# A change to a kernel

A Trainium2 kernel in raw Bass. Each change is traced through the code before it is run; then its result is given, and at the end why.

## The kernel

This version passes the check below. Parts that the changes do not touch are left out, as marked.

~~~python
import concourse.bass as bass
from concourse import mybir
from contextlib import ExitStack
def gnn_ffn_kernel(nc, x, src, dst, W1_l, b1, W1_r, W2_l, b2, W2_r, wr, br, F1, fb1, F2, fb2, out):
    fp32, f32r = mybir.dt.float32, mybir.dt.float32r
    i32, u32 = mybir.dt.int32, mybir.dt.uint32
    ALU, ACT, AX = mybir.AluOpType, mybir.ActivationFunctionType, mybir.AxisListType
    ds = bass.ds
    N, D = x.shape
    E = dst.shape[0]
    H = F1.shape[1]
    P = 128
    KD, KH = D // P, H // P
    R, TN = 125, 4
    GN = R * TN
    NG = N // GN
    NE, TE, EC = 100, 5, P
    NT = N // NE
    NC = N // R
    EPS = 1e-5
# ... lines 21 to 28 stand in the diff
    rec = nc.dram_tensor("edge_records", [2 * E + 2 * EC, 4], fp32).ap()
    h_dram = nc.dram_tensor("hidden", [N, D], fp32).ap()
# ... lines 31 to 36 stand in the diff
        def sb(name, shape, dt=fp32):
            return ctx.enter_context(nc.sbuf_tensor("sb_" + name, shape, dt))
        def sems(prefix, names):
            return {n: ctx.enter_context(nc.semaphore(prefix + n)) for n in names.split()}
        ident, ones = sb("ident", [P, P]), sb("ones", [P, P])
        ones_r = sb("ones_r", [2, P], f32r)
        iota_n, tile_base = sb("iota_n", [P, GN]), sb("tile_base", [P, NT])
        tri = sb("tri", [R, R])
        col_rank = sb("col_rank", [R, NC])
        lane = sb("lane", [R, 2])
# ... lines 47 to 50 left out
        w_hi = {n: sb(n + "_hi", [P, KD, D], f32r) for n in convs}
        w_lo = {n: sb(n + "_lo", [P, KD, D], f32r) for n in convs}
# ... lines 53 to 64 left out
        X, XN = sb("X", [P, 2, TN, D]), sb("XN", [P, 2, TN, D])
        G, GB = sb("G", [P, 2, TE, D]), sb("GB", [P, 2, TE, D])
        O = sb("O", [R, 2, TN, D])
        S = sb("S", [P, 2, TE, NE])
        idx = sb("idx", [P, 2, TE], u32)
# ... lines 70 to 73 left out
        U = sb("U", [P, 4 * 2 * KD * GN], f32r)
        part = 2 * KD * GN
        XTH, XTL, ATH, ATL = (U[:, n * part:(n + 1) * part].rearrange("p (s k n) -> p s k n", s=2, k=KD)
                              for n in range(4))
        HTH, HTL = (U[:, n * KH * GN:(n + 1) * KH * GN].rearrange("p (h n) -> p h n", h=KH) for n in range(2))
        CTH, CTL = sb("CTH", [P, KD, GN], f32r), sb("CTL", [P, KD, GN], f32r)
        GL = sb("GL", [P, 2, GN])
        BG, X2, YO = X[0:R], XN[0:R], G[0:R, :, 0:TN, :]
# ... lines 82 to 93 stand in the diff
        blk_last_i, blk_last = sb("blk_last_i", [1, R], i32), sb("blk_last", [1, R])
        near_i, near = sb("near_i", [R, 2], i32), sb("near", [R, 2])
        thr, blk_f, blk_cnt, lo_f = (sb(n, [R, TN]) for n in ("thr", "blk_f", "blk_cnt", "lo_f"))
        blk_u, lo_i = sb("blk_u", [R, TN], u32), sb("lo_i", [R, TN], i32)
        CH_MAX = -(-E // EC)
# ... lines 99 to 101 left out
        fix_start, fix_chunks, fix_before = (sb(n, [1, NG], i32) for n in ("fix_start", "fix_chunks", "fix_before"))
        fix_list, fix_num = sb("fix_list", [1, NG], i32), sb("fix_num", [1, 1], i32)
        place, place_col = sb("place", [1, NG]), sb("place_col", [NG, 1])
        fix_rec = sb("fix_rec", [EC, 4])
        fix_sums = stage[:, 0:(KD + 1) * GN].rearrange("p (d n) -> p d n", d=KD + 1)
        WIDE = NC + 1
        def wides(t, n, dt=fp32):
            flat = t[0:R].rearrange("p s k d -> p (s k d)")
# ... lines 110 to 124 stand in the diff
        def rows_of(t, g):
            return t.rearrange("(g k p) d -> g p k d", k=TN, p=R)[ds(g, 1)].rearrange("g p k d -> (g p) k d")
        def operand(e, n):
            own = (n < KD) == (e is b)
            return own, n % KD, n % KD + (0 if own else KD)
        dst_blk, src_blk = (t.rearrange("(p j) -> p j", p=R) for t in (dst, src))
        dst_i, src_i = wx[0].bitcast(i32), wx[1].bitcast(i32)
        flat = "p k n -> p (k n)"
        weights = [(w, KD, stage[:, n * KD * D:(n + 1) * KD * D], w_hi[c], w_lo[c])
                   for n, (c, w) in enumerate(zip(convs, (W1_l, W1_r, W2_l, W2_r)))]
        weights += [(F1, KD, stage[:, :], f1_hi, f1_lo), (F2, KH, stage[:, :], f2_hi, f2_lo)]
        @block.sync
        def _(sp):
            sp.dma_start(dst_i, dst_blk).then_inc(q["dst_in"], 16)
            sp.dma_start(src_i, src_blk).then_inc(q["src_in"], 16)
            sp.wait_ge(q["near_set"], 1)
            sp.dma_start(near_i[1:R, 0:1], dst_blk[0:R - 1, EB - 1:EB]).then_inc(q["near_in"], 16)
# ... lines 142 to 161 stand in the diff
                if not first:
                    sp.wait_ge(a["xn"], g - 1)
                sp.dma_start(X[0:R, s], rows_of(x, g)).then_inc(a[f"x{s}"], 16)
            def load_records(g, s4):
                _, starts = nc.values_load_multi_w_load_instructions(lo_row[0:1, ds(TE * g, TE)], engines=[mybir.EngineType.SP],
                                                                     min_val=0, max_val=E)
                for j, start in enumerate(starts):
                    sp.dma_start(edge_tab[:, ds(TE * g + j, 1), :].rearrange("p a w -> p (a w)"),
                                 rec[ds(start, EC), :]).then_inc(a[f"rec{s4}"], 16)
# ... lines 171 to 193 left out
            def repair(f, second):
                sp.wait_ge(q["fix_ok"], 1)
                num = sp.value_load(fix_num[0:1, 0:1], min_val=0, max_val=NG)
                with sp.If(num > 0):
                    with sp.Fori(0, num) as k:
# ... lines 199 to 202 left out
                        sp.dma_start(X[0:R, 0], rows_of(x, g)).then_inc(f["rows"], 16)
                        sp.dma_start(XN[0:R, 0], rows_of(h_dram if second else x, g)).then_inc(f["rows"], 16)
                        with sp.Fori(0, chunks) as j:
                            sp.wait_ge(f["free"], before + j + 1)
                            sp.dma_start(fix_rec[:, :], rec[ds(start + EC * j, EC), :]).then_inc(f["rec"], 16)
# ... lines 208 to 210 left out
                        sp.sem_inc(f["landed"], 1)
                sp.sem_inc(f["done"], 1)
# ... lines 213 to 217 left out
            def load_xb(g, s, first):
# ... lines 219 to 221 left out
                sp.dma_start(X[0:R, s], rows_of(x, g)).then_inc(b[f"x{s}"], 16)
# ... lines 223 to 240 left out
                if g - 1 < NG:
                    load_xb(g - 1, (g - 1) % 2, False)
            for s in range(2):
                sp.wait_ge(b[f"st{s}"], 16 * (NG // 2))
            repair(fb, True)
# ... lines 246 to 251 stand in the diff
            def wait_apart(done, count):
                pool.wait_ge(done, count)
                gp.tensor_tensor(pool_scrap[:, :], ones[0:1, 0:1], ones[0:1, 0:1], ALU.mult)
            def iota(t, pattern, base, mult):
                return gp.iota(t, pattern, base=base, channel_multiplier=mult, allow_small_or_imprecise_dtypes=True)
            gp.memset(ident[:, :], 0.0)
            gp.memset(tri[:, :], 1.0).then_inc(q["pool_step"], 1)
            pool.wait_ge(q["pool_step"], 1)
            gp.affine_select(out=ident[:, :], in_=ident[:, :], compare_op=ALU.not_equal, fill=1.0, base=0,
# ... lines 261 to 269 left out
            iota(lane[:, 1:2], [[0, 1]], NC, NC).then_inc(q["pool_const"], 1)
            for n, t in enumerate((b1, b2, fb2)):
                gp.dma_start(bias_in[:, n, :], t.rearrange("(a d) -> a d", a=1).broadcast_to([2, D])).then_inc(q["bias_ld"], 16)
            gp.dma_start(fb1_col[:, :], fb1.rearrange("(h p) -> p h", p=P)).then_inc(q["bias_ld"], 16)
            gp.dma_start(wr_row[:, :], wr.rearrange("d a -> a d").broadcast_to([R, D])).then_inc(q["bias_ld"], 16)
            gp.dma_start(br_col[:, :], br.rearrange("(a d) -> a d", a=1).broadcast_to([R, 1])).then_inc(q["bias_ld"], 16)
            pool.wait_ge(q["blk_idx"], 1)
            for k in range(TN):
                gp.indirect_dma_start(out=wg[k].bitcast(i32), out_offset=None, in_=dst_blk,
                                      in_offset=bass.IndirectOffsetOnAxis(ap=blk_u[:, k:k + 1], axis=0),
                                      bounds_check=R - 1, oob_is_err=False).then_inc(q["row_in"], 16)
            def fetch(out_t, table, offsets, done):
                for j in range(offsets.shape[1]):
                    gp.indirect_dma_start(out=out_t[:, j], out_offset=None, in_=table,
                                          in_offset=bass.IndirectOffsetOnAxis(ap=offsets[:, j:j + 1], axis=0),
                                          bounds_check=N - 1, oob_is_err=False).then_inc(done, 16)
            def edge_sources(g, s, done):
                gp.tensor_copy(idx[:, s, :], edge_tab[:, ds(TE * g, TE), 0].bitcast(i32)).then_inc(done, 1)
                wait_apart(done, g + 1)
# ... lines 289 to 300 left out
            def repair(f, second):
                pool.wait_ge(q["fix_ok"], 1)
                num = pool.value_load(fix_num[0:1, 0:1], min_val=0, max_val=NG)
                with pool.If(num > 0):
                    with pool.Fori(0, num) as k:
# ... lines 306 to 308 left out
                        with pool.Fori(0, chunks) as j:
                            pool.wait_ge(f["rec"], 16 * (before + j) + 16)
                            pool.sem_inc(q["waited"], 1)
                            gp.tensor_copy(idx[:, 0, 0:1], fix_rec[:, 0:1].bitcast(i32)).then_inc(f["idx"], 1)
                            pool.wait_ge(f["idx"], before + j + 1)
                            pool.sem_inc(q["waited"], 1)
                            fetch((GB if second else G)[:, 0], h_dram if second else x, idx[:, 0, 0:1], q["fix_ga"])
                            pool.wait_ge(q["fix_ga"], 16)
                            gp.inc_swdge_sem([q["fix_ga"]], [16], mode="sub")
                            pool.sem_inc(f["in"], 1)
                pool.wait_ge(f["done"], 1)
# ... lines 320 to 322 left out
            def gather_h(g, s, first):
                if not first:
                    pool.wait_ge(b["A"], 2 * g - 2)
                edge_sources(g, s, b["idx"])
                fetch(GB[:, s], h_dram, idx[:, s], b[f"ga{s}"])
            for g in range(4):
                gather_h(g, g % 2, g < 2)
            with pool.Fori(2, NG // 2) as i:
# ... lines 331 to 338 stand in the diff
                gp.tensor_copy(iq[:, s, :], q_tab[:, ds(TN * n, TN)]).then_inc(c["idx"], 1)
                wait_apart(c["idx"], n + 1)
                fetch(SG[:, s], stat_dram, iq[:, s], c[f"g{s}"])
                fetch(BG[:, s], out, ig[:, s], c[f"g{s}"])
            def store_selected(done, s):
                pool.wait_ge(c["y"], 2 * done)
                gp.tensor_copy(isc[:, s, :], n_tab[:, ds(TN * done - TN, TN)]).then_inc(c["sidx"], 1)
                wait_apart(c["sidx"], done)
                for k in range(TN):
# ... lines 348 to 364 stand in the diff
                pool.wait_ge(c[f"sc{s}"], 16 * TN * octs)
        @block.vector
        def _(dve):
            v = nc.vector
            taken = {}
            def after(ins, on):
                taken[on.name] = taken.get(on.name, 0) + 1
                ins.then_inc(on, 1)
                dve.wait_ge(on, taken[on.name])
            def weight_low(n):
                _, _, at, hi, lo = weights[n]
                dve.wait_ge(q["w_hi"], n + 1)
                after(v.tensor_tensor(lo[:, :, :].rearrange(flat), at, hi[:, :, :].rearrange(flat).bitcast(fp32),
                                      ALU.subtract), q["w_lo"])
            st = q["dve_step"]
            v.memset(edge_tab[:, 0, :], 0.0)
            v.memset(MV[:, :, :, :], 0.0)
            v.memset(SG[:, :, :, :], 0.0)
            v.memset(eps_col[:, :], EPS)
            v.memset(pad_rec[:, :], 0.0)
# ... lines 385 to 390 stand in the diff
            dve.wait_ge(q["dst_in"], 16)
            v.tensor_copy(dst_f, dst_i)
            dve.wait_ge(q["near_in"], 48)
            v.tensor_copy(blk_last[:, :], blk_last_i[:, :]).then_inc(q["blk_last_ok"], 1)
            after(v.tensor_copy(near[:, :], near_i[:, :]), st)
            v.tensor_tensor(goes_on[:, 1:EB], dst_f[:, 1:EB], dst_f[:, 0:EB - 1], ALU.is_equal)
            v.tensor_tensor(goes_on[:, 0:1], dst_f[:, 0:1], near[:, 0:1], ALU.is_equal)
            after(v.tensor_tensor(goes_on[:, EB:EB + 1], dst_f[:, EB - 1:EB], near[:, 1:2], ALU.is_equal), st)
# ... lines 399 to 407 left out
            after(v.tensor_copy(run_end[:, 2:3], to_end[:, 0:1]), q["ends"])
            dve.wait_ge(q["pool_const"], 1)
            dve.wait_ge(q["blk_all"], 1)
            for k in range(TN):
                v.tensor_scalar(wgb[k][:, 0:R], banks[0][0:R, 0:R], thr[:, k:k + 1], 0.0, ALU.is_lt, ALU.add,
                                accum_out=blk_f[:, k:k + 1])
            after(v.memset(carry_row[:, :, :], 0.0), st)
            after(v.tensor_copy(blk_u[:, :], blk_f[:, :]), q["blk_idx"])
            weight_low(0)
            dve.wait_ge(q["ends_in"], 16)
# ... lines 418 to 421 left out
            after(v.tensor_copy(carry_row[:, 1, 0:R - 1], scan_row[:, 1, 1:R]), q["carries"])
            dve.wait_ge(q["bias_ld"], 16 * 6)
# ... lines 424 to 431 left out
            dve.wait_ge(q["carry_ld"], 16)
# ... lines 433 to 438 left out
            dve.wait_ge(q["src_in"], 16)
            after(v.tensor_copy(stat[:, :, 0].bitcast(i32), src_i), q["rec_done"])
            dve.wait_ge(q["row_in"], 16 * TN)
            for k in range(TN):
                v.tensor_scalar(wgb[k], wg[k].bitcast(i32), thr[:, k:k + 1], 0.0, ALU.is_lt, ALU.add,
                                accum_out=blk_cnt[:, k:k + 1])
            after(v.tensor_copy(lane_cnt[:, :], ones[0:R, 0:1]), st)
            after(v.scalar_tensor_tensor(lo_f[:, :], blk_f[:, :], float(EB), blk_cnt[:, :], ALU.mult, ALU.add), st)
            after(v.tensor_copy(lo_i[:, :], lo_f[:, :]), q["lo_done"])
            weight_low(len(convs))
            dve.wait_ge(q["lo_in"], 16)
            flag, first, number, chunk_f, listed, until, key = (t[:, :] for t in grp)
# ... lines 451 to 470 left out
            after(v.tensor_tensor(place[:, :], key, flag, ALU.mult), q["place"])
            v.tensor_tensor(number, until, listed, ALU.subtract)
            dve.wait_ge(q["listed"], 1)
            after(v.tensor_copy(place_col[:, :], banks[1][0:NG, 0:1]), st)
            after(v.tensor_scalar(place_at, iota_n[0:NG, 1:NG + 1], place_col[:, 0:1], None, ALU.is_equal), q["place"])
            v.tensor_copy(fix_before[:, :], number)
            v.tensor_copy(fix_num[:, :], fix_sum[:, :])
            dve.wait_ge(q["listed"], 2)
            after(v.tensor_scalar(fix_list[:, :], banks[2][0:1, 0:NG], float(-N), 0.0, ALU.add, ALU.max), st)
            dve.sem_inc(q["fix_ok"], 1)
            for f in (fa, fb):
                dve.sem_inc(f["free"], 1)
            weight_low(len(convs) + 1)
            def low_parts(g, s, e, blocks):
                for n in blocks:
                    own, d, bank = operand(e, n)
                    hi, lo = (XTH, XTL) if own else (ATH, ATL)
                    dve.wait_ge(e["hi"], 2 * KD * g + n + 1)
                    v.tensor_tensor(lo[:, s, d, :], banks[bank][:, 0:GN], hi[:, s, d, :].bitcast(fp32),
                                    ALU.subtract).then_inc(e["lo"], 1)
            def edge_ends(g, s, e, first):
                if not first:
                    dve.wait_ge(e["A"], KD * (g - 1))
                v.scalar_tensor_tensor(S[:, s], iota_n[:, :].rearrange("p (j n) -> p j n", j=TE), tile_base[:, ds(TE * g, 1)],
                                       edge_tab[:, ds(TE * g, TE), 1:2].broadcast_to([P, TE, NE]),
                                       ALU.add, ALU.is_equal).then_inc(e["S"], 1)
            def stats_a(g, s, turn):
# ... lines 498 to 506 left out
                for k in range(TN + TE):
                    rows = R if k < TN else P
# ... lines 509 to 538 left out
            def counted(on, base, per):
                n = [0]
                def step_(ins):
# ... lines 542 to 545 left out
                    dve.sem_inc(q["waited"], 1)
                return step_, n
            def repair(f, second):
                CHUNK_STEPS, ROW_STEPS = (4 if second else 7), (21 if second else 13)
                dve.wait_ge(q["fix_ok"], 1)
                num = dve.value_load(fix_num[0:1, 0:1], min_val=0, max_val=NG)
                with dve.If(num > 0):
                    with dve.Fori(0, num) as k:
# ... lines 554 to 558 left out
                        with dve.Fori(0, chunks) as j:
                            chunk, n = counted(f["step"], CHUNK_STEPS * (before + j), CHUNK_STEPS)
                            dve.wait_ge(f["in"], before + j + 1)
                            dve.sem_inc(q["waited"], 1)
# ... lines 563 to 570 left out
                            v.tensor_scalar(S[:, 0].rearrange("p k n -> p (k n)"), iota_n[:, :], edge_at[:, 0, 0:1], None,
                                            ALU.is_equal).then_inc(f["op"], 1)
# ... lines 573 to 575 left out
                            dve.sem_inc(f["free"], 1)
# ... lines 577 to 583 left out
                        dve.wait_ge(f["rows"], 32 * k + 32)
                        dve.sem_inc(q["waited"], 1)
# ... lines 586 to 594 left out
                        if not second:
# ... lines 596 to 599 left out
                            last.then_inc(f["row_in"], 1)
                        else:
                            dve.sem_inc(f["row_in"], 1)
# ... lines 603 to 608 left out
                        last.then_inc(f["lo"], 1)
                        dve.wait_ge(f["D"], k + 1)
                        for m in range(TN // 2):
                            rows = (X[0:R, 0] if second else O[:, 0])[:, 2 * m:2 * m + 2, :].rearrange("p k d -> p (k d)")
# ... lines 613 to 629 left out
            def x1_b(g, s, turn):
                dve.wait_ge(b["D"], g + 1)
                dve.wait_ge(b[f"x{s}"], 16 * (turn + 1))
                for m in range(TN // 2):
                    rows = X[0:R, s, 2 * m:2 * m + 2, :].rearrange("p k d -> p (k d)")
# ... lines 635 to 658 left out
            def router_b(g, s):
# ... lines 660 to 671 left out
                v.tensor_scalar(stat[:, ds(TN * g, TN), 2], wdot[:, s, :], br_col[:, 0:1], None, ALU.add).then_inc(b["tab"], 1)
# ... lines 673 to 682 left out
            dve.wait_ge(fa["done"], 1)
# ... lines 684 to 694 left out
            dve.wait_ge(b["base"], NG)
            repair(fb, True)
            dve.wait_ge(fb["done"], 1)
            dve.wait_ge(b["tab"], NG)
            cs = c["step"]
# ... lines 700 to 705 stand in the diff
            after(v.tensor_scalar(half_i, bits, 16, None, ALU.logical_shift_right), cs)
            after(v.tensor_copy(hi, half_i), cs)
            after(v.tensor_scalar(half_i, bits, 2 ** HALF_BITS - 1, None, ALU.bitwise_and), cs)
            after(v.tensor_copy(lo, half_i), cs)
            after(v.tensor_scalar(scrap, stat[:, :, 1], 1.0, None, ALU.add), cs)
            after(v.reciprocal(rank, scrap), cs)
            v.memset(stat[:, :, 3], 0.0)
            after(v.tensor_tensor(stat[:, :, 1], stat[:, :, 1], rank, ALU.mult), c["stat_done"])
            def search(data, level):
# ... lines 715 to 717 left out
                with dve.Fori(0, DIGITS // 2) as i:
                    for m in range(2):
                        n = 2 * i + (DIGITS * level + m)
                        for j in range(3):
                            last = v.tensor_scalar(wg[3 + j], data, trial[:, j:j + 1], 0.0, ALU.is_ge, ALU.add,
                                                   accum_out=lane_cnt3[:, j:j + 1])
                        last.then_inc(c["counted"], 1)
                        v.tensor_scalar(steps[1 - m][:, :], steps[m][:, :], 0.25, None, ALU.mult)
                        dve.wait_ge(c["total"], n + 1)
                        v.tensor_scalar(reach[:, :], banks[0][0:R, 0:3], float(KSEL), 0.0, ALU.is_ge, ALU.add,
                                        accum_out=digit[:, :]).then_inc(c["cand"], 1)
                        dve.wait_ge(c["cand"], 3 * n + 1)
                        v.scalar_tensor_tensor(found[:, :], digit[:, :], steps[m][:, 0:1], found[:, :], ALU.mult,
                                               ALU.add).then_inc(c["cand"], 1)
                        dve.wait_ge(c["cand"], 3 * n + 2)
                        v.tensor_scalar(trial[:, :], steps[1 - m][:, :], found[:, 0:1], None, ALU.add).then_inc(c["cand"], 1)
                        dve.wait_ge(c["cand"], 3 * n + 3)
            search(hi, 0)
            v.tensor_scalar(above, hi, found[:, 0:1], None, ALU.is_gt)
            after(v.tensor_scalar(equal, hi, found[:, 0:1], None, ALU.is_equal), cs)
            after(v.scalar_tensor_tensor(rank, lo, 1.0, equal, ALU.add, ALU.mult), cs)
            after(v.scalar_tensor_tensor(upto, above, float(2 ** (HALF_BITS + 1)), rank, ALU.mult, ALU.add), cs)
# ... lines 740 to 747 stand in the diff
            after(v.tensor_copy(rank, banks[1][0:R, 0:NC]), cs)
            after(v.tensor_tensor_scan(upto, scrap, col_sum, 0.0, ALU.mult, ALU.add), cs)
# ... lines 750 to 763 stand in the diff
                v.tensor_scalar(m8far[:, :], m8[:, :], 0.0, FAR, ALU.is_equal, ALU.mult)
                v.match_replace(key, m8[:, :], key, 0.0).then_inc(c["max8"], 1)
                dve.wait_ge(c["max8"], 2 * m + 2)
                v.tensor_scalar(n_tab[:, ds(OCT * m, OCT)], m8[:, :], float(-R), lane[:, 0:1], ALU.mult, ALU.add)
# ... lines 768 to 773 stand in the diff
                    dve.wait_ge(c["T"], KD * (n - 1))
                for k in range(TN):
                    last = v.tensor_scalar(X2[:, s, k, :], BG[:, s, k, :], SG[:, s, k, 0:1], SG[:, s, k, 1:2],
                                           ALU.subtract, ALU.mult)
                last.then_inc(c["x2"], 1)
            def low_c(n):
                for d in range(KD):
                    dve.wait_ge(c["hiT"], KD * n + d + 1)
                    v.tensor_tensor(CTL[:, d, :], banks[d][:, 0:GN], CTH[:, d, :].bitcast(fp32), ALU.subtract).then_inc(c["loT"], 1)
            def hidden_c(n, first):
                for h in range(KH):
# ... lines 785 to 789 left out
                    v.tensor_tensor(HTL[:, h, :], GL[:, h % 2, :], HTH[:, h, :].bitcast(fp32), ALU.subtract).then_inc(c["hlo"], 1)
            def result_c(n, s, turn, first, m):
# ... lines 792 to 794 left out
                for k in (2 * m, 2 * m + 1):
                    last = v.scalar_tensor_tensor(YO[:, s, k, :], banks[6 + m][0:R, (k % 2) * D:(k % 2) * D + D],
                                                  SG[:, s, k, 2:3], BG[:, s, k, :], ALU.mult, ALU.add)
                last.then_inc(c["y"], 1)
            def turn_c(n, s, turn, first):
                hidden_c(n, first and s == 0)
                norm_c(n + 1, 1 - s, turn + s, first and s == 0)
                result_c(n, s, turn, first, 0)
# ... lines 803 to 815 stand in the diff
        def _(act):
            s_ = nc.scalar
            def high_parts(g, s, e, first, blocks):
                for n in blocks:
                    own, d, bank = operand(e, n)
# ... lines 821 to 823 left out
                    s_.activation((XTH if own else ATH)[:, s, d, :], banks[bank][:, 0:GN], ACT.Copy).then_inc(e["hi"], 1)
# ... lines 825 to 850 left out
            def load_weight(n):
                w, k, at, _, _ = weights[n]
                if n >= len(convs):
                    act.wait_ge(q["w_lo"], n)
                act.dma_start(at.rearrange("p (k n) -> p k n", k=k), w.rearrange("(k p) n -> p k n", p=P)).then_inc(q["w_ld"], 16)
            for n in range(len(convs)):
                load_weight(n)
            for n, (_, _, at, hi, _) in enumerate(weights):
                if n >= len(convs):
                    load_weight(n)
                    act.wait_ge(q["w_ld"], 16 * (n + 1))
                else:
                    act.wait_ge(q["w_ld"], 16 * len(convs))
                s_.activation(hi[:, :, :].rearrange(flat), at, ACT.Copy).then_inc(q["w_hi"], 1)
# ... lines 865 to 887 left out
            def repair(f, second):
                act.wait_ge(q["fix_ok"], 1)
# ... lines 890 to 902 left out
                act.wait_ge(f["done"], 1)
# ... lines 904 to 928 left out
            with act.Fori(2, NG // 2 - 1) as i:
                turn_b(2 * i, 0, i, 4)
                turn_b(2 * i + 1, 1, i, 4)
            turn_b(NG - 2, 0, NG // 2 - 1, 4)
            turn_b(NG - 1, 1, NG // 2 - 1, 4, True)
            for s in range(2):
# ... lines 935 to 941 stand in the diff
                    if not first and d == 0:
                        act.wait_ge(c["h1"], KH * n)
                    s_.activation(CTH[:, d, :], banks[d][:, 0:GN], ACT.Copy).then_inc(c["hiT"], 1)
            def turn_c(n, first):
                for h in range(KH):
                    act.wait_ge(c["h1"], KH * n + h + 1)
                    if not first or h >= 2:
                        act.wait_ge(c["hlo"], KH * n + h - 1)
                    s_.activation(GL[:, h % 2, :], banks[2 + h % 4][:, 0:GN], ACT.Gelu_apprx_tanh,
                                  bias=fb1_col[:, h:h + 1]).then_inc(c["gelu"], 1)
                high_c(n + 1, False)
# ... lines 953 to 959 left out
        def _(pe):
            t = nc.tensor
            pe.wait_ge(q["blk_last_ok"], 1)
            pe.wait_ge(q["pool_const"], 1)
            t.matmul(banks[0][0:R, 0:R], ones[0:1, 0:R], blk_last[:, :], start=True, stop=True).then_inc(q["blk_all"], 1)
            pe.wait_ge(q["place"], 1)
            t.matmul(banks[1][0:NG, 0:1], place[:, :], ones[0:1, 0:1], start=True, stop=True).then_inc(q["listed"], 1)
            pe.wait_ge(q["place"], 2)
            t.matmul(banks[2][0:1, 0:NG], lane[0:NG, 0:1], place_at, start=True, stop=True).then_inc(q["listed"], 1)
            pe.wait_ge(q["w_lo"], len(convs))
# ... lines 970 to 973 left out
            def transposes(rows, done):
                for d in range(KD):
                    for k in range(TN):
                        last = t.transpose(banks[d][:, R * k:R * k + R], rows[0:R, k, P * d:P * d + P], ident[0:R, 0:R])
                    last.then_inc(done, 1)
            def neighbours(edges, s, done):
                for d in range(KD):
# ... lines 981 to 983 left out
                    last.then_inc(done, 1)
            def dense(s, bias, wl, wr_, done):
                for k in range(TN):
                    o = banks[4 + 2 * s + k // 2][0:R, (k % 2) * D:(k % 2) * D + D]
                    t.matmul(o, ones_r[:, 0:R], bias_r[:, bias, :], start=True, stop=False)
                    for d in range(KD):
                        at = slice(R * k, R * k + R)
                        three(o, XTH[:, s, d, at], XTL[:, s, d, at], w_hi[wr_][:, d, :], w_lo[wr_][:, d, :], False)
                        last = three(o, ATH[:, s, d, at], ATL[:, s, d, at], w_hi[wl][:, d, :], w_lo[wl][:, d, :], d == KD - 1)
                last.then_inc(done, 1)
            def inputs_a(g, s, first):
                pe.wait_ge(a["gn"], g + 1)
                pe.wait_ge(a["S"], g + 1)
                if not first:
                    pe.wait_ge(a["lo"], 2 * KD * g - KD)
                neighbours(GB[:, s], s, a["A"])
                pe.wait_ge(a["xn"], g + 1)
                if not first:
                    pe.wait_ge(a["lo"], 2 * KD * g)
                transposes(XN[:, s], a["T"])
            def outputs_a(g, s, first):
                pe.wait_ge(a["lo"], 2 * KD * (g + 1))
# ... lines 1006 to 1019 left out
            def inputs_b(g, s, turn, first):
                pe.wait_ge(b[f"h{s}"], 16 * (turn + 1))
                if not first:
                    pe.wait_ge(b["lo"], 2 * KD * g - KD)
# ... lines 1024 to 1026 left out
                if not first:
                    pe.wait_ge(b["lo"], 2 * KD * g)
                neighbours(GB[:, s], s, b["A"])
            def outputs_b(g, s, first):
                pe.wait_ge(b["lo"], 2 * KD * (g + 1))
# ... lines 1032 to 1034 left out
            def repair(f, second):
                pe.wait_ge(q["fix_ok"], 1)
                num = pe.value_load(fix_num[0:1, 0:1], min_val=0, max_val=NG)
                with pe.If(num > 0):
                    with pe.Fori(0, num) as k:
# ... lines 1040 to 1042 left out
                        with pe.Fori(0, chunks) as j:
                            pe.wait_ge(f["op"], before + j + 1)
                            for d in range(KD + 1):
                                rows = GB[:, 0, 0, P * d:P * d + P] if d < KD else ones[:, :]
# ... lines 1047 to 1049 left out
                        pe.wait_ge(f["row_in"], k + 1)
                        transposes(XN[:, 0], f["T"])
                        pe.wait_ge(f["lo"], k + 1)
                        dense(0, int(second), "w2l" if second else "w1l", "w2r" if second else "w1r", f["D"])
                pe.wait_ge(f["done"], 1)
# ... lines 1055 to 1066 left out
            outputs_b(NG - 1, 1, False)
            pe.wait_ge(b["x1s"], NG)
            repair(fb, True)
            for level in range(2):
                with pe.Fori(0, DIGITS) as i:
# ... lines 1072 to 1086 stand in the diff
                    pe.wait_ge(c["loT"], KD * n)
                transposes(X2[:, s], c["T"])
            def turn_c(n, s, first):
                pe.wait_ge(c["loT"], KD * (n + 1))
                for h in range(KH):
                    if not first or h >= 4:
                        pe.wait_ge(c["gelu"], KH * n + h - 3)
                    o = banks[2 + h % 4][:, 0:GN]
                    for d in range(KD):
                        at = slice(P * h, P * h + P)
                        t.matmul(o, f1_hi[:, d, at], CTH[:, d, :], start=(d == 0), stop=False)
                        t.matmul(o, f1_hi[:, d, at], CTL[:, d, :], start=False, stop=False)
                        last = t.matmul(o, f1_lo[:, d, at], CTH[:, d, :], start=False, stop=(d == KD - 1))
                    last.then_inc(c["h1"], 1)
                for k in range(TN):
                    if k == TN - 1:
                        rows_c(n + 1, 1 - s, False)
                    if not first and k % 2 == 0:
                        pe.wait_ge(c["y"], 2 * n - 1 + k // 2)
                    o = banks[6 + k // 2][0:R, (k % 2) * D:(k % 2) * D + D]
                    t.matmul(o, ones_r[:, 0:R], bias_r[:, 2, :], start=True, stop=False)
                    for h in range(KH):
                        if k == 0:
                            pe.wait_ge(c["hlo"], KH * n + h + 1)
                        at = slice(R * k, R * k + R)
                        last = three(o, HTH[:, h, at], HTL[:, h, at], f2_hi[:, h, :], f2_lo[:, h, :], h == KH - 1)
                    if k % 2:
                        last.then_inc(c["m2a" if k == 1 else "m2b"], 1)
# ... lines 1115 to 1137 left out
~~~

## The check

Each version is built for the chip and then run in the instruction-level simulator with its race detector on. The run must end, and the outputs must be finite and agree with the reference within bounds. A version can fail by a data race, a semaphore race, a deadlock, NaN or inf, wrong values, a read of memory that it has not written, or a refusal by the build. The simulator fills memory that was never written with NaN and refuses most reads of bytes that still belong to an earlier tile.

## Change 1, to the kernel above

~~~diff
--- before.py
+++ after.py
@@ -21,8 +21,12 @@
     KSEL = N // 2 - 1
     EB = E // R
     OCT = 8
-    OCT_MAX = NC // OCT
-    OCT_MIN = -(-KSEL // (R * OCT))
+    MAIN_OCTS = -(-KSEL // (R * OCT))
+    MAIN = MAIN_OCTS * OCT
+    REST_OCTS = -(-(KSEL // NC + 1) * (NC - MAIN) // (R * OCT))
+    OVER_OCTS = 4
+    OVER = OVER_OCTS * OCT
+    OVER_MAX = -(-(NC - MAIN) // OVER)
     FAR = 1.0e6
     HALF_BITS = 16
     DIGITS = HALF_BITS // 2
@@ -31,6 +35,7 @@
     ends_dram = nc.dram_tensor("run_ends", [5, R], fp32).ap()
     carry_dram = nc.dram_tensor("run_carries", [2, R], fp32).ap()
     lo_dram = nc.dram_tensor("tile_starts", [NT], i32).ap()
+    rest_dram = nc.dram_tensor("rest_rows", [(REST_OCTS + 1) * OCT * R, 2], i32).ap()
     stat_dram = nc.dram_tensor("row_stats", [N, 4], fp32).ap()
     ctx = ExitStack()
     with ctx:
@@ -82,12 +87,15 @@
         SG = sb("SG", [R, 2, TN, 4])
         ig, iq, isc = (sb(n, [R, 2, TN], u32) for n in ("ig", "iq", "isc"))
         m8, m8far = sb("m8", [R, OCT]), sb("m8far", [R, OCT])
-        n_tab, q_tab = sb("n_tab", [R, (OCT_MAX + 1) * OCT], u32), sb("q_tab", [R, (OCT_MAX + 1) * OCT], u32)
+        n_tab, q_tab = (sb(n, [R, (MAIN_OCTS + REST_OCTS + 1) * OCT], u32) for n in ("n_tab", "q_tab"))
+        over_rows, over_at = sb("over_rows", [R, OVER, 2], u32), sb("over_at", [R, OVER], u32)
+        over_cnt, over_first = sb("over_cnt", [R, 1]), sb("over_first", [R, 1])
         found, digit, lane_cnt, need = (sb(n, [R, 1]) for n in ("found", "digit", "lane_cnt", "need"))
         trial, reach, lane_cnt3 = (sb(n, [R, 3]) for n in ("trial", "reach", "lane_cnt3"))
         steps = [sb(f"steps{n}", [R, 3]) for n in range(2)]
-        lane_max = sb("lane_max", [1, 1])
-        oct_f, oct_i, oct_n = sb("oct_f", [1, 1]), sb("oct_i", [1, 1], i32), sb("oct_n", [1, 1], i32)
+        lane_max, oct_f, over_f = (sb(n, [1, 1]) for n in ("lane_max", "oct_f", "over_f"))
+        rest_f, steps_f = sb("rest_f", [1, REST_OCTS]), sb("steps_f", [1, OVER_MAX])
+        oct_n, over_n = sb("oct_n", [1, 1], i32), sb("over_n", [1, 1], i32)
         run_end = sb("run_end", [R, 5])
         run_row, carry_row, scan_row = sb("run_row", [1, 5, R]), sb("carry_row", [1, 2, R]), sb("scan_row", [1, 2, R])
         carry_in = sb("carry_in", [R, 2])
@@ -110,15 +118,16 @@
             return [flat[:, i * WIDE:i * WIDE + NC] for i in range(n)]
         wx, wxn, wg, wgb = wides(X, 5), wides(XN, 5), wides(G, 6), wides(GB, 6)
         place_at = GB[0:NG].rearrange("p s k d -> p (s k d)")[:, 0:NG]
+        no_row = wgb[5].bitcast(i32)
         goes_on = XN[0:R].rearrange("p s k d -> p (s k d)")[:, 0:WIDE]
         banks = [ctx.enter_context(nc.psum_tensor(f"ps_{i}", [P, 512], fp32)) for i in range(8)]
-        q = sems("q_", "dst_in src_in near_in pool_step pool_const bias_ld w_ld w_hi w_lo ends ends_out ends_in carries "
-                       "fix_ok fix_ga place listed carries_out carry_ld blk_last_ok blk_all blk_idx row_in lo_done lo_out lo_in rec_done rec_out dve_step near_set waited")
+        q = sems("q_", "dst_in src_in near_in pool_step pool_const bias_ld w_ld w_hi w_lo ends dram_out ends_in carries "
+                       "rest_set rest_out fix_ok fix_ga place listed carry_ld blk_last_ok blk_all blk_idx row_in lo_done lo_in rec_done rec_out dve_step near_set waited")
         a = sems("a_", "x0 x1 rec0 rec1 rec2 rec3 st0 st1 ga0 ga1 idx stats aggr sqrt rstd nmr nme xn gn S T A D hi lo h")
         fix_names = "done free rec idx in step aggr sqrt op sums rows row_step row_aggr row_sqrt row_in T lo D res st landed"
         fa, fb = sems("fa_", fix_names), sems("fb_", fix_names)
         b = sems("b_", "h0 h1 x0 x1 ga0 ga1 st0 st1 idx S Sw T A D hi lo x1s stats aggr sqrt rstd nmr dot prod tab base")
-        c = sems("c_", "step counted total cand tie_in tie_sums lanes all_max octs stat_done stat_out max8 tab8 idx sidx g0 g1 sc0 sc1 "
+        c = sems("c_", "step counted total cand octs over8 over rest_in stat_done stat_out max8 tab8 idx sidx g0 g1 sc0 sc1 "
                        "x2 T hiT loT h1 gelu hhi hlo m2a m2b y")
         ctx.enter_context(nc.allow_non_contiguous_dma(reason="a few columns of the set-up"))
         block = ctx.enter_context(nc.Block())
@@ -142,20 +151,24 @@
             sp.dma_start(near_i[0:R - 1, 1:2], dst_blk[1:R, 0:1]).then_inc(q["near_in"], 16)
             sp.dma_start(blk_last_i[:, :], dst_blk[:, EB - 1:EB].rearrange("p a -> a p")).then_inc(q["near_in"], 16)
             sp.wait_ge(q["ends"], 1)
-            sp.dma_start(ends_dram.rearrange("c p -> p c"), run_end[:, :]).then_inc(q["ends_out"], 16)
-            sp.wait_ge(q["ends_out"], 16)
+            sp.dma_start(ends_dram.rearrange("c p -> p c"), run_end[:, :]).then_inc(q["dram_out"], 16)
+            sp.wait_ge(q["dram_out"], 16)
             sp.dma_start(run_row[:, :, :], ends_dram[None, :, :]).then_inc(q["ends_in"], 16)
             sp.wait_ge(q["carries"], 1)
-            sp.dma_start(carry_dram[None, :, :], carry_row[:, :, :]).then_inc(q["carries_out"], 16)
-            sp.wait_ge(q["carries_out"], 16)
+            sp.dma_start(carry_dram[None, :, :], carry_row[:, :, :]).then_inc(q["dram_out"], 16)
+            sp.wait_ge(q["dram_out"], 32)
             sp.dma_start(carry_in[:, :], carry_dram.rearrange("c p -> p c")).then_inc(q["carry_ld"], 16)
             sp.wait_ge(q["rec_done"], 1)
             sp.dma_start(rec[0:E, :].rearrange("(p j) w -> p j w", p=R), stat[:, :, :]).then_inc(q["rec_out"], 16)
             sp.dma_start(rec[E:E + EC, :], pad_rec[:, :]).then_inc(q["rec_out"], 16)
+            sp.wait_ge(q["rest_set"], 1)
+            sp.dma_start(rest_dram.rearrange("(p a) w -> p (a w)", p=R),
+                         no_row[:, 0:2 * (REST_OCTS + 1) * OCT]).then_inc(q["rest_out"], 16)
             sp.wait_ge(q["lo_done"], 1)
-            sp.dma_start(lo_dram.rearrange("(p k) -> p k", k=TN), lo_i[:, :]).then_inc(q["lo_out"], 16)
-            sp.wait_ge(q["lo_out"], 16)
+            sp.dma_start(lo_dram.rearrange("(p k) -> p k", k=TN), lo_i[:, :]).then_inc(q["dram_out"], 16)
+            sp.wait_ge(q["dram_out"], 48)
             sp.dma_start(lo_row[:, :], lo_dram[None, :]).then_inc(q["lo_in"], 16)
+            sp.wait_ge(q["rest_out"], 16)
             sp.wait_ge(q["rec_out"], 32)
             sp.wait_ge(q["lo_in"], 16)
             def load_x(g, s, first):
@@ -246,6 +259,17 @@
             sp.wait_ge(c["stat_done"], 1)
             sp.dma_start(stat_dram.rearrange("(p c) w -> p c w", p=R), stat[:, :, :]).then_inc(c["stat_out"], 16)
             sp.wait_ge(c["stat_out"], 16)
+            sp.wait_ge(c["octs"], 1)
+            octs = sp.value_load(oct_n[0:1, 0:1], min_val=MAIN_OCTS + 1, max_val=MAIN_OCTS + REST_OCTS)
+            overs = sp.value_load(over_n[0:1, 0:1], min_val=1, max_val=OVER_MAX)
+            sp.wait_ge(c["over"], 16 * OVER * overs)
+            sp.sem_inc(q["waited"], 1)
+            with sp.Fori(MAIN_OCTS, octs + 1) as m:
+                for w, tab in enumerate((n_tab, q_tab)):
+                    rows = rest_dram.rearrange("(m c p) w -> m p c w", c=OCT, p=R)[ds(m - MAIN_OCTS, 1), :, :, w]
+                    sp.dma_start(tab[:, ds(OCT * m, OCT)], rows.rearrange("m p c -> (m p) c").bitcast(u32)).then_inc(c["rest_in"], 16)
+                sp.wait_ge(c["rest_in"], 32 * (m - (MAIN_OCTS - 1)))
+                sp.sem_inc(q["waited"], 1)
         @block.gpsimd
         def _(pool):
             gp = nc.gpsimd
@@ -331,8 +355,8 @@
                 for s in range(2):
                     gather_h(2 * i + s, s, False)
             repair(fb, True)
-            def fetch_selected(n, s, octs_made, first):
-                pool.wait_ge(c["tab8"], octs_made)
+            def fetch_selected(n, s, octs_made, first, rest=False):
+                pool.wait_ge(c["rest_in" if rest else "tab8"], 32 * octs_made if rest else octs_made)
                 if not first:
                     pool.wait_ge(c["y"], 2 * n - 2)
                 gp.tensor_copy(ig[:, s, :], n_tab[:, ds(TN * n, TN)])
@@ -348,17 +372,38 @@
                     gp.indirect_dma_start(out=out, out_offset=bass.IndirectOffsetOnAxis(ap=isc[:, s, k:k + 1], axis=0),
                                           in_=YO[:, s, k, :], in_offset=None,
                                           bounds_check=N - 1, oob_is_err=False).then_inc(c[f"sc{s}"], 16)
+            def list_over(step, first):
+                if not first:
+                    pool.wait_ge(c["over8"], 3 * OVER_OCTS * (step + 1))
+                    pool.sem_inc(q["waited"], 1)
+                for m in range(OVER_OCTS):
+                    if first:
+                        pool.wait_ge(c["over8"], 3 * m + 3)
+                    for k in range(OCT * m, OCT * m + OCT):
+                        gp.indirect_dma_start(out=rest_dram, out_offset=bass.IndirectOffsetOnAxis(ap=over_at[:, k:k + 1], axis=0),
+                                              in_=over_rows[:, k, :], in_offset=None,
+                                              bounds_check=(REST_OCTS + 1) * OCT * R - 1, oob_is_err=False).then_inc(c["over"], 16)
             pool.wait_ge(c["stat_out"], 16)
-            pool.wait_ge(c["octs"], 1)
-            octs = pool.value_load(oct_n[0:1, 0:1], min_val=OCT_MIN, max_val=OCT_MAX)
             fetch_selected(0, 0, 1, True)
             fetch_selected(1, 1, 1, True)
+            pool.wait_ge(q["rest_out"], 16)
+            list_over(0, True)
+            pool.wait_ge(c["octs"], 1)
+            octs = pool.value_load(oct_n[0:1, 0:1], min_val=MAIN_OCTS + 1, max_val=MAIN_OCTS + REST_OCTS)
+            overs = pool.value_load(over_n[0:1, 0:1], min_val=1, max_val=OVER_MAX)
+            with pool.Fori(1, overs) as i:
+                list_over(i, False)
             fetch_selected(2, 0, 2, False)
             store_selected(1, 0)
-            with pool.Fori(1, octs) as i:
+            with pool.Fori(1, MAIN_OCTS - 1) as i:
                 fetch_selected(2 * i + 1, 1, i + 1, False)
                 store_selected(2 * i, 1)
                 fetch_selected(2 * i + 2, 0, i + 2, False)
+                store_selected(2 * i + 1, 0)
+            with pool.Fori(MAIN_OCTS - 1, octs) as i:
+                fetch_selected(2 * i + 1, 1, MAIN_OCTS, False)
+                store_selected(2 * i, 1)
+                fetch_selected(2 * i + 2, 0, i + (2 - MAIN_OCTS), False, True)
                 store_selected(2 * i + 1, 0)
             store_selected(2 * octs, 1)
             for s in range(2):
@@ -385,6 +430,7 @@
             v.memset(wxn[1], 1.0)
             for k in range(TN):
                 v.memset(wg[k].bitcast(i32), N)
+            after(v.memset(no_row, N), q["rest_set"])
             after(v.memset(near_i[:, :], -1), q["near_set"])
             v.memset(pad_rec[:, 1:2], -FAR)
             dst_f, one, from_start, to_end, deg = wx[2], wxn[1], wxn[2], wxn[3], wxn[4]
@@ -700,6 +746,7 @@
             hi, lo, above, equal, flip, bits = wxn[0], wxn[1], wxn[2], wxn[3], wxn[4].bitcast(i32), wgb[0].bitcast(i32)
             half_i, strict, ties, scrap, key, rank = wgb[1].bitcast(i32), wgb[2], wgb[3], wgb[4], wgb[5], wg[0]
             col_sum, upto = wg[1], wg[2]
+            place_in_lane, all_keys, over_key = wgb[1], wgb[4], wg[5]
             w_bits = stat[:, :, 2].bitcast(i32)
             after(v.tensor_scalar(flip, w_bits, 31, -2 ** 31, ALU.arith_shift_right, ALU.bitwise_or), cs)
             after(v.tensor_tensor(bits, flip, w_bits, ALU.bitwise_xor), cs)
@@ -740,8 +787,8 @@
             after(v.tensor_scalar(lo, upto, -1.0, None, ALU.add), cs)
             search(lo, 1)
             v.tensor_scalar(ties, lo, found[:, 0:1], None, ALU.is_equal)
-            v.tensor_scalar(strict, lo, found[:, 0:1], 0.0, ALU.is_gt, ALU.add, accum_out=lane_cnt[:, :]).then_inc(c["tie_in"], 1)
-            dve.wait_ge(c["tie_sums"], 1)
+            v.tensor_scalar(strict, lo, found[:, 0:1], 0.0, ALU.is_gt, ALU.add, accum_out=lane_cnt[:, :]).then_inc(c["counted"], 1)
+            dve.wait_ge(c["total"], 2 * DIGITS + 1)
             v.tensor_copy(col_sum, banks[2][0:R, 0:NC])
             after(v.tensor_scalar(need[:, :], banks[0][0:R, 0:1], -1.0, float(KSEL), ALU.mult, ALU.add), cs)
             v.memset(scrap, 1.0)
@@ -750,14 +797,13 @@
             after(v.tensor_tensor(upto, upto, col_sum, ALU.subtract), cs)
             after(v.tensor_tensor(rank, upto, rank, ALU.add), cs)
             after(v.scalar_tensor_tensor(scrap, rank, need[:, 0:1], ties, ALU.is_lt, ALU.mult), cs)
-            after(v.scalar_tensor_tensor(rank, strict, 1.0, scrap, ALU.mult, ALU.add, accum_out=lane_cnt[:, :]), c["lanes"])
-            v.tensor_tensor(key, rank, col_rank[:, :], ALU.mult)
-            dve.wait_ge(c["all_max"], 1)
-            after(v.tensor_reduce(lane_max[:, :], banks[3][0:1, 0:R], AX.X, ALU.max), cs)
-            after(v.tensor_scalar(oct_f[:, :], lane_max[:, :], float(OCT - 1), None, ALU.add), cs)
-            after(v.tensor_copy(oct_i[:, :], oct_f[:, :]), cs)
-            after(v.tensor_scalar(oct_n[:, :], oct_i[:, :], 3, None, ALU.logical_shift_right), c["octs"])
-            octs = dve.value_load(oct_n[0:1, 0:1], min_val=OCT_MIN, max_val=OCT_MAX)
+            v.memset(upto, 1.0)
+            after(v.tensor_tensor(rank, strict, scrap, ALU.add), cs)
+            after(v.tensor_tensor_scan(place_in_lane, upto, rank, 0.0, ALU.mult, ALU.add), cs)
+            v.tensor_scalar(over_cnt[:, :], place_in_lane[:, NC - 1:NC], float(-MAIN), 0.0, ALU.add, ALU.max).then_inc(c["counted"], 1)
+            after(v.tensor_tensor(all_keys, rank, col_rank[:, :], ALU.mult), cs)
+            after(v.scalar_tensor_tensor(key, place_in_lane, MAIN + 0.5, all_keys, ALU.is_lt, ALU.mult), cs)
+            after(v.tensor_tensor(over_key, all_keys, key, ALU.subtract), cs)
             def next_eight(m):
                 v.max(m8[:, :], key).then_inc(c["max8"], 1)
                 dve.wait_ge(c["max8"], 2 * m + 1)
@@ -768,6 +814,21 @@
                 v.scalar_tensor_tensor(q_tab[:, ds(OCT * m, OCT)], m8far[:, :], lane[:, 1:2], m8[:, :], ALU.add,
                                        ALU.subtract).then_inc(c["tab8"], 1)
                 dve.wait_ge(c["tab8"], m + 1)
+            def next_over(step):
+                for m in range(OVER_OCTS):
+                    at, done = slice(OCT * m, OCT * m + OCT), 3 * (OVER_OCTS * step + m)
+                    v.max(m8[:, :], over_key).then_inc(c["over8"], 1)
+                    dve.wait_ge(c["over8"], done + 1)
+                    v.tensor_scalar(m8far[:, :], m8[:, :], 0.0, FAR, ALU.is_equal, ALU.mult)
+                    v.match_replace(over_key, m8[:, :], over_key, 0.0).then_inc(c["over8"], 1)
+                    dve.wait_ge(c["over8"], done + 2)
+                    v.tensor_scalar(over_rows[:, at, 0], m8[:, :], float(-R), lane[:, 0:1], ALU.mult, ALU.add)
+                    v.scalar_tensor_tensor(over_rows[:, at, 1], m8far[:, :], lane[:, 1:2], m8[:, :], ALU.add, ALU.subtract)
+                    last = v.scalar_tensor_tensor(over_at[:, at], iota_n[0:R, at], over_first[:, 0:1], m8far[:, :], ALU.add, ALU.add)
+                    last.then_inc(c["over8"], 1)
+                    dve.wait_ge(c["over8"], done + 3)
+                    dve.sem_inc(q["waited"], 1)
+                v.tensor_scalar(over_first[:, :], over_first[:, :], float(OVER), None, ALU.add)
             def norm_c(n, s, turn, first):
                 dve.wait_ge(c[f"g{s}"], 2 * 16 * TN * (turn + 1))
                 if not first:
@@ -803,13 +864,33 @@
                 low_c(n + 1)
                 result_c(n, s, turn, first, 1)
             next_eight(0)
+            dve.wait_ge(c["total"], 2 * DIGITS + 2)
+            v.tensor_reduce(lane_max[:, :], banks[7][0:1, 0:R], AX.X, ALU.max)
+            v.tensor_copy(over_first[:, :], banks[7][0:R, P:P + 1])
+            after(v.tensor_copy(oct_f[:, :], banks[7][0:1, P + 1:P + 2]), cs)
+            v.tensor_scalar(rest_f[:, :], tile_base[0:1, 0:REST_OCTS * (R * OCT // NE):R * OCT // NE], oct_f[:, 0:1], 0.0,
+                            ALU.is_lt, ALU.add, accum_out=need[0:1, :])
+            after(v.tensor_scalar(steps_f[:, :], iota_n[0:1, 0:OVER * OVER_MAX:OVER], lane_max[:, 0:1], 0.0,
+                                  ALU.is_lt, ALU.add, accum_out=over_f[:, :]), cs)
+            v.tensor_scalar(over_n[:, :], over_f[:, :], 1.0, None, ALU.max)
+            after(v.tensor_scalar(oct_n[:, :], need[0:1, :], 1.0, float(MAIN_OCTS), ALU.max, ALU.add), c["octs"])
+            octs = dve.value_load(oct_n[0:1, 0:1], min_val=MAIN_OCTS + 1, max_val=MAIN_OCTS + REST_OCTS)
+            overs = dve.value_load(over_n[0:1, 0:1], min_val=1, max_val=OVER_MAX)
             next_eight(1)
             norm_c(0, 0, 0, True)
             low_c(0)
+            next_over(0)
+            with dve.Fori(1, overs) as i:
+                dve.wait_ge(c["over"], 16 * OVER * i)
+                dve.sem_inc(q["waited"], 1)
+                next_over(i)
             turn_c(0, 0, 0, True)
             turn_c(1, 1, 0, True)
-            with dve.Fori(1, octs) as i:
+            with dve.Fori(1, MAIN_OCTS - 1) as i:
                 next_eight(i + 1)
+                turn_c(2 * i, 0, i, False)
+                turn_c(2 * i + 1, 1, i, False)
+            with dve.Fori(MAIN_OCTS - 1, octs) as i:
                 turn_c(2 * i, 0, i, False)
                 turn_c(2 * i + 1, 1, i, False)
         @block.scalar
@@ -935,7 +1016,7 @@
                 base_b(NG - 2 + s, s, NG // 2 - 1, False)
             repair(fb, True)
             act.wait_ge(c["octs"], 1)
-            octs = act.value_load(oct_n[0:1, 0:1], min_val=OCT_MIN, max_val=OCT_MAX)
+            octs = act.value_load(oct_n[0:1, 0:1], min_val=MAIN_OCTS + 1, max_val=MAIN_OCTS + REST_OCTS)
             def high_c(n, first):
                 for d in range(KD):
                     act.wait_ge(c["T"], KD * n + d + 1)
@@ -1072,15 +1153,17 @@
                     pe.wait_ge(c["counted"], i + (DIGITS * level + 1))
                     t.matmul(banks[0][0:R, 0:3], ones[0:R, 0:R], lane_cnt3[:, :], start=True, stop=True).then_inc(c["total"], 1)
             ties = wgb[3]
-            pe.wait_ge(c["tie_in"], 1)
+            pe.wait_ge(c["counted"], 2 * DIGITS + 1)
             t.matmul(banks[0][0:R, 0:1], ones[0:R, 0:R], lane_cnt[:, :], start=True, stop=True)
             t.matmul(banks[1][0:R, 0:NC], tri[:, :], ties, start=True, stop=True)
-            t.matmul(banks[2][0:R, 0:NC], ones[0:R, 0:R], ties, start=True, stop=True).then_inc(c["tie_sums"], 1)
-            pe.wait_ge(c["lanes"], 1)
-            t.matmul(banks[3][0:1, 0:R], lane_cnt[:, :], ident[0:R, 0:R], start=True, stop=True).then_inc(c["all_max"], 1)
+            t.matmul(banks[2][0:R, 0:NC], ones[0:R, 0:R], ties, start=True, stop=True).then_inc(c["total"], 1)
+            pe.wait_ge(c["counted"], 2 * DIGITS + 2)
+            t.matmul(banks[7][0:1, 0:R], over_cnt[:, :], ident[0:R, 0:R], start=True, stop=True)
+            t.matmul(banks[7][0:R, P:P + 1], tri[:, :], over_cnt[:, :], start=True, stop=True)
+            t.matmul(banks[7][0:R, P + 1:P + 2], ones[0:R, 0:R], over_cnt[:, :], start=True, stop=True).then_inc(c["total"], 1)
             pe.wait_ge(q["w_lo"], len(weights))
             pe.wait_ge(c["octs"], 1)
-            octs = pe.value_load(oct_n[0:1, 0:1], min_val=OCT_MIN, max_val=OCT_MAX)
+            octs = pe.value_load(oct_n[0:1, 0:1], min_val=MAIN_OCTS + 1, max_val=MAIN_OCTS + REST_OCTS)
             def rows_c(n, s, first):
                 pe.wait_ge(c["x2"], n + 1)
                 if not first:
~~~

### Trace

1. Hunks in order.
   - Constants: MAIN_OCTS, REST_OCTS, OVER and OVER_MAX replace OCT_MAX and OCT_MIN.
   - DRAM `rest_dram`.
   - SBUF tables: `n_tab`/`q_tab` resized; `over_rows`, `over_at`, `over_cnt`, `over_first`, `rest_f`, `steps_f`, `over_n` added.
   - `no_row` names `wgb[5]` in GB.
   - Semaphores: `dram_out` merges three; `rest_set`, `rest_out`, `over8`, `over`, `rest_in` are new; `tie_in`, `tie_sums`, `lanes`, `all_max` go.
   - SP: fills `rest_dram`, later loads `n_tab`/`q_tab` from it.
   - Pool: `list_over`, the loops split at MAIN_OCTS-1.
   - DVE: `no_row` memset, scan and split keys, `next_over`, new counts from bank 7, loops split.
   - ACT: load bounds. PE: three matmuls into bank 7.

2. Sizes. N is not printed. `wides(X, 5)` fits 5*(NC+1) columns in 2*TN*D, and two D-wide outputs share a bank, so D = 256 suits and NC is at most 408. Take NC = 400, N = 50000: KSEL = 24999, MAIN_OCTS = 25, MAIN = 200. REST_OCTS = ceil(63*200/1000) = 13, OVER = 32, OVER_MAX = 7. At most 62 lanes can be full and one more partial, so the overflow is at most 12600 rows, under 13000. The tables have 39*8 = 312 columns instead of 408, which saves 768 bytes and more than covers 384 bytes of `over_*` plus scalars. Semaphores: three swapped for three in `q`, four for three in `c`; the count falls by one.

3. Merged `dram_out`. SP waits 16, 32, 48 after each successive DMA, so only one is ever in flight. The exact totals make each wait unambiguous.

4. Initial fill. `after(v.memset(no_row, N), q["rest_set"])` writes 400 columns; SP reads `0:2*14*8` = 224, for 125 lanes: 28000 words, exactly 14000 rows of two. Could GB be rewritten before that DMA has read it? Printed set-up writes `wgb[k]` for k < 4 and `place_at` in the first NG columns; `wgb[5]` begins at 2005. Some set-up lines are left out. Layer writes to GB need gathers whose indices come from record loads, and SP issues those after `sp.wait_ge(q["rest_out"], 16)`. That wait orders the reuse.

5. Keys on DVE. `v.memset(upto, 1.0)` is followed by an awaited `rank = strict + scrap`, then the scan with state*1 + rank gives the inclusive place. `place < 200.5` keeps the first 200 in `key`, and `over_key = all_keys - key` holds the others. `all_keys` is `wgb[4]`, the former `scrap`, whose last read was awaited. `place_in_lane` is `wgb[1]`, the former `half_i`, dead by then. `over_key` is `wg[5]`, the search's scratch, also dead. It overlaps YO slot 1 (columns 1280 to 2303 against 2005 to 2404): does a turn write YO before the overflow listing ends? `result_c` first runs in `turn_c(0, ...)`, after the `next_over` loop on the same engine, whose last `over8` wait retired the readers. BG is X and X2 is XN, so `norm_c(0, ...)` touches neither G nor GB.

6. Counts. `counted` reaches 2*DIGITS from the searches, then strict makes +1 and `over_cnt` +2; PE's `total` mirrors them. Strict's sums are awaited before `over_cnt` is issued, so no two increments compete for one wait. The three bank-7 matmuls write columns 0:125, 128 and 129, each its own group with start; the Trainium skill's PSUM page says `first_mm` clears bits over the bank but not data, so earlier columns survive. Only the last increments; the TensorE page says matmuls complete in program order. Bank 7 is next written by `turn_c` on PE, which is behind `pe.wait_ge(c["octs"], 1)`, raised after DVE's reads. Earlier users are behind the layer-b waits.

7. Number formulas. `tile_base[0:1, 0:130:10]` is meant to be 0, 1000, ..., 12000; its iota line is left out, but its use with `TE * g` and 500-wide `iota_n` gives 500 per group, hence 100 per column. Counting entries below the total gives ceil(total/1000). `iota_n[0:1, 0:224:32]` has seven entries, giving ceil(max/32). `need` is free for accumulation, its last read awaited. `oct_n = max(need, 1) + 25` lies in 26 to 38; `over_n` lies in 1 to 7. `over_n` precedes the awaited `oct_n` in DVE order, so `octs` covers both.

8. Row listing. A valid m8 gives n = -125*m8 + lane[:,0] and q = lane[:,1] - m8; zero gives FAR in q and in `over_at`, and the scatter's bound 13999 drops it. Destination is `iota_n` column + `over_first`. Is the prefix exclusive? The same `tri` product feeds the tie rank compared by `is_lt` with `need`, which needs an exclusive prefix; its definition is partly left out. So lanes occupy disjoint runs. After 32 places `over_first` grows by 32; the next read comes after an awaited `max`. Source u32, destination i32: the issue is from gpsimd, where the DMA page permits a cast, and values are far below 2^24.

9. Handshake over `over`. Trip 0: DVE raises `over8` 3, 6, 9, 12; Pool waits `3 * m + 3` and issues 8 scatters for each, 32 in total, 512 counts. Trip 1: DVE waits `16 * OVER * i` = 512, so `over_at` slices are no longer read; then `over8` reaches 24, which Pool awaits as 12*(1+1). Last trip 6: DVE waits 3072, Pool waits 84, and 3584 follows. SP waits 512*overs, the increments of the first `overs` steps. Nothing issues more until that count has landed, so partial completions cannot meet it. Rows are unique and the fill is awaited by Pool's `q["rest_out"]`.

10. Can these circle? Before `list_over(0)` Pool needs `stat_out`, `tab8` 1 and `rest_out`. DVE needs group 0 gathered for `norm_c(0)`, then PE and ACT, which are released by `octs`, raised earlier. Pool's second `octs` wait comes after that. Group 2's fetch waits y = 2, produced by `turn_c(0)`, which needs groups 0 and 1 only. No circle appears.

11. Pool loops. First loop i = 1 to 23: fetches 3, 4, ..., 47, 48, with `tab8` up to 25; DVE makes `next_eight(2)` to `next_eight(24)`, total 25. Second loop i = 24: fetch 49 belongs to oct 24; fetch 50 to oct 25 waits `rest_in` 32*(24-23) = 32. SP's first trip m = 25 delivers 32. The last, i = octs-1, waits 32*(octs-24); SP's m runs to octs inclusive, octs-24 trips. Its row block is at most 13 of 0 to 13. Table columns end at 8*38+8 = 312. SP awaits both DMAs each trip, so `rest_in` is exact. SP's view gives row c*125 + p, matching the compact order, with equal dtypes after `bitcast(u32)`. Padding is N for both, so gather and store drop it.

12. Turns. DVE's split loops cover 1 to octs-1 together; PE and ACT use the same `octs`; stores total 2*octs. `octs` has one writer on all engines.

13. Weighing. No printed line gives a fault. The riskiest access is SP's load of `rest_dram` against the indirect scatters; `sp.wait_ge(c["over"], 16 * OVER * overs)` closes it. Residual doubt rests on the left-out set-up users of `wgb[5]` and the u32-to-i32 scatter. The forecast is a pass.

Verdict before the run: it passes the check (chance of passing: 82 in 100).

### Result

The version passed the check.

## Why change 1 passed

A near version failed with a semaphore race:

~~~text
SemaphoreRace: Pool (I-8125) waits for semaphore $232 c_rest_in >= 32, which can be met by SP (I-1567) (incremented it to 16), SP (I-1574) (incremented it to 32) and also by SP (I-1567) (incremented it to 48), SP (I-1574) (incremented it to 64): on hardware the wait may pass after either.
~~~

From that version to this one:

~~~diff
--- before.py
+++ after.py
@@ -269,4 +269,6 @@
                     rows = rest_dram.rearrange("(m c p) w -> m p c w", c=OCT, p=R)[ds(m - MAIN_OCTS, 1), :, :, w]
                     sp.dma_start(tab[:, ds(OCT * m, OCT)], rows.rearrange("m p c -> (m p) c").bitcast(u32)).then_inc(c["rest_in"], 16)
+                sp.wait_ge(c["rest_in"], 32 * (m - (MAIN_OCTS - 1)))
+                sp.sem_inc(q["waited"], 1)
         @block.gpsimd
         def _(pool):
~~~

The place most easily broken is the counting on `c["rest_in"]`. Each trip of SP's new loop issues two DMAs that both add 16 to it, one for `n_tab` and one for `q_tab`, and Pool's second loop waits for `32 * octs_made` before it copies that oct's columns. Without a stop between trips, the second trip's DMAs are in flight with the first's, and their increments can bring the count to 32 before both tables of the first oct have landed.

The near version lacked exactly `sp.wait_ge(c["rest_in"], 32 * (m - (MAIN_OCTS - 1)))` and the `sem_inc` after it. Its message names Pool's wait for `c_rest_in >= 32` and shows the same two SP instructions, I-1567 and I-1574, incrementing to 16 and 32, then to 48 and 64.

With the line, and with step 2's assumed MAIN_OCTS of 25, trip m = 25 waits for 32 and trip 26 for 64, so no later DMA starts before the earlier pair is complete, and 32 has one meaning. The deciding rule is in the message, and the Trainium skill's DMA page agrees: two DMAs in flight that share a semaphore can fill each other's count. Upstream, `sp.wait_ge(c["over"], 16 * OVER * overs)` keeps these loads behind the scatters.

The trace in hindsight. The forecast was right. Step 11 decided it for the near version's fault: it noted that "SP awaits both DMAs each trip, so `rest_in` is exact". Step 13 called the load of `rest_dram` against the scatters the riskiest access, closed by the wait on `over`; the near version's run shows its fault a few lines further on, where the loop's own wait was missing. Step 10 speaks of Pool's "second `octs` wait", but the new code has only one wait on `c["octs"]` in Pool, after `list_over(0, True)`. The step 2 sizes assumed N = 50000 and NC = 400, since the shapes are not printed. Steps 4, 7 and 8 leaned on left-out set-up lines, the `tile_base` iota and the `tri` definition; the pass settles these for the simulator. The doubt about the u32-to-i32 scatter is settled there too; on a chip it is not run.

To carry over. Where a loop issues several DMAs on one semaphore and another engine waits for a per-trip total, check that the issuer awaits that total, or a signal that follows the other engine's wait, directly or through further engines, before the next trip's DMAs start.
